# A change to a kernel

A Trainium2 kernel in raw Bass for eight cores. Each change is traced through the code before it is run; then its result is given, and at the end why.

## The inputs

The reference program's inputs, by name, type and shape, before any split over the cores:

~~~text
L0_attn_x: float32 [8, 2048, 1024]
L0_attn_Wq: float32 [1024, 1024]
L0_attn_Wk: float32 [1024, 1024]
L0_attn_Wv: float32 [1024, 1024]
L0_attn_Wo: float32 [1024, 1024]
L0_attn_gamma: float32 [1024]
L0_attn_beta: float32 [1024]
L0_attn_Wg1: float32 [1024, 64]
L0_attn_Wg2: float32 [64, 1024]
L0_ffn_W: float32 [1024, 1024]
L0_ffn_b: float32 [1024]
L0_ffn_lora_down: float32 [4, 100]
L0_ffn_lora_up: float32 [50, 4]
L0_ffn_down_aux: float32 [100, 1024]
L0_ffn_up_aux: float32 [1024, 50]
~~~

## The kernel

This version passes the check below. Parts that the changes do not touch are left out, as marked.

~~~python
import numpy as np
import ml_dtypes
import concourse.bass as bass
import concourse.mybir as mybir
from concourse.bass_utils import run_bass_kernel_spmd
F32 = mybir.dt.float32
BF16 = mybir.dt.bfloat16
I32 = mybir.dt.int32
AF = mybir.ActivationFunctionType
ALU = mybir.AluOpType
T = 2048
E = 1024
H = 16
DH = 64
CH = 128
NCH = T // CH
NPAIR = H // 2
NTILE = T // 128
# ... lines 19 to 26 stand in the diff
def A(ten, row0, col0, dims, rowcount=None):
    stride = ten.shape[1]
    if rowcount is None:
        rowcount = ten.shape[0] - row0
    return bass.AP(ten, row0 * stride + col0, [[stride, rowcount]] + list(dims))
# ... lines 32 to 39 left out
def _consts():
# ... lines 41 to 63 left out
        lamcb[0:64, p * DH:(p + 1) * DH] = lamc[2 * p]
        lamcb[64:128, p * DH:(p + 1) * DH] = lamc[2 * p + 1]
# ... lines 66 to 115 stand in the diff
    dx = nc.dram_tensor("x", [T, E], F32, kind="ExternalInput").ap()
    dxt = nc.dram_tensor("xt", [NB * 128, 2048], F32, kind="ExternalInput").ap()
    dws = [nc.dram_tensor(n, [E, E], F32, kind="ExternalInput").ap()
# ... lines 119 to 133 left out
    off = {}
    def mk(name, shape, dt, at=None):
        nonlocal cur
        size = shape[1] * (2 if dt == BF16 else 4)
        if at is None:
            cur = (cur + 63) // 64 * 64
            at = cur
            cur += size
        off[name] = at
        return nc.alloc_sbuf_tensor_at(name, shape, dt, offset=at)
    WS = [mk(n, [128, 8192], BF16) for n in ("WQ", "WK", "WV", "WF", "WO")]
    WG1 = mk("WG1", [128, 1024], BF16)
    WG2 = mk("WG2", [128, 512], BF16)
    RING = [mk(f"RING{i}", [128, 1024], F32) for i in range(NRING)]
    XN = [mk(f"XN{i}", [128, 1024], BF16) for i in range(2)]
    XNT = [mk(f"XNT{i}", [128, 2048], BF16) for i in range(2)]
    QT = [mk(f"QT{i}", [128, 2048], BF16) for i in range(2)]
# ... lines 151 to 158 stand in the diff
    KTM = mk("KTM", [128, 1024], BF16)
# ... lines 160 to 166 stand in the diff
    LAMKB = mk("LAMKB", [128, 1024], BF16)
    LAMCB = mk("LAMCB", [128, 512], BF16)
    IDB = mk("IDB", [128, 128], BF16)
# ... lines 170 to 203 stand in the diff
    s_out = [sem(f"ring{i}_stored") for i in range(NRING)]
    s_last = sem("last_stored")
    s_id = sem("ident_loaded")
# ... lines 207 to 216 stand in the diff
    s_kv0 = sem("kv_zeroed")
# ... lines 218 to 224 stand in the diff
    s_ktm = sem("ktm_stored")
    s_o = sem("o_summed")
# ... lines 227 to 235 stand in the diff
    LOADS = [("x", t) for t in range(4)]
    LOADS += [("w", w, k) for w in (WQ, WK, WV, WF) for k in range(8)]
    LOADS += [("x", 4), ("x", 5)]
    LOADS += [("w", WO, k) for k in range(8)]
    for b in range(NB):
        LOADS += [("r", b, 0), ("r", b, 1)]
        if 2 * b + 7 < NTILE:
            LOADS += [("x", 2 * b + 6), ("x", 2 * b + 7)]
    RPOS = {e: n for n, e in enumerate(LOADS)}
    def loaded(e):
# ... lines 246 to 290 stand in the diff
            sp.wait_ge(s_res, 4 * b + 2 * h + 2)
            n = RPOS[("r", b, h)]
            sp.dma_start(out=dy[b * 128:(b + 1) * 128, h * 1024:(h + 1) * 1024],
                         in_=RING[n % NRING][:]).then_inc(s_out[n % NRING], 16)
        nout = [0] * NRING
        for n, e in enumerate(LOADS):
            i = n % NRING
            if n >= NRING:
                old = LOADS[n - NRING]
                if old[0] == "x":
                    sp.wait_ge(s_xn, old[1] + 1)
                elif old[0] == "r":
                    store(old[1], old[2])
# ... lines 304 to 310 stand in the diff
                src = dx[e[1] * 128:(e[1] + 1) * 128, :]
            elif e[0] == "r":
                src = dxt[e[1] * 128:(e[1] + 1) * 128, e[2] * 1024:(e[2] + 1) * 1024]
            else:
                src = dws[e[1]][e[2] * 128:(e[2] + 1) * 128, :]
            sp.dma_start(out=RING[i][:], in_=src).then_inc(s_ring[i], 16)
# ... lines 317 to 328 left out
        for c in range(2):
            for u in range(2):
                n = RPOS[("r", b, u)]
                sp.wait_ge(s_res, 4 * b + 2 * c + u + 1)
                sp.dma_start(
                    out=bass.AP(dy.tensor, b * 128 * 2048 + u * 1024 + c * 128,
                                [[2048, 128], [256, 4], [1, 128]]),
                    in_=A(RING[n % NRING], 0, c * 128, [[256, 4], [1, 128]])).then_inc(s_last, 16)
        for i in range(NRING):
            if nout[i]:
# ... lines 339 to 387 stand in the diff
                                  op0=ALU.mult).then_inc(s_half, 1)
            elif kind == "wf":
                k, h = st[1], st[2]
                dve.wait_ge(*loaded(("w", WF, k)))
# ... lines 392 to 414 stand in the diff
                    dve.wait_ge(s_m, 4 * 16)
                dve.wait_ge(s_s, 2 * g + w + 1)
                if g >= 1:
                    dve.wait_ge(s_o, g)
                dve.tensor_tensor(out=SAB[:, w * 1024:(w + 1) * 1024], in0=PS[:],
                                  in1=MASKT[:, w * 1024:(w + 1) * 1024],
# ... lines 421 to 453 stand in the diff
                dve.wait_ge(*summed(st))
# ... lines 455 to 461 stand in the diff
                c, u = st[1], st[2]
                n = 4 * (NB - 1) + 2 * c + u
# ... lines 464 to 490 stand in the diff
                for i in range(8):
                    act.wait_ge(s_u, 8 * w + i + 1)
                    act.activation(out=dst[i // 4][:, (i % 4) * 512:(i % 4 + 1) * 512],
                                   in_=BANK[i], func=AF.Silu).then_inc(s_ua, 1)
# ... lines 495 to 517 stand in the diff
                if kind == "Q" and u == 0:
# ... lines 519 to 576 stand in the diff
                    pe.wait_ge(*cast_done(w, k))
                    for i in range(8):
                        b, u = i // 4, i % 4
                        if k == 0 and w == WQ and u == 0:
                            pe.wait_ge(s_xte, 2 * b + 2)
                        if k == 0 and w != WQ:
                            pe.wait_ge(s_ua, 8 * (w - 1) + i + 1)
                        if w == WV:
                            c, n = u // 2, u % 2
                            mm = pe.matmul(
# ... lines 587 to 590 left out
                        else:
                            for j in range(2):
                                oc = 2 * u + j
                                mm = pe.matmul(
                                    BANK[i][:, j * 256:(j + 1) * 256],
                                    WS[w][:, k * 1024 + oc * 128:k * 1024 + (oc + 1) * 128],
                                    XNT[b][:, k * 256:(k + 1) * 256],
                                    start=(k == 0 and j == 0), stop=(k == 7 and j == 1))
                        if k == 7:
                            mm.then_inc(s_u, 1)
            elif kind == "lp":
# ... lines 602 to 620 stand in the diff
                b = st[1]
# ... lines 622 to 628 stand in the diff
            elif kind == "gd":
                b, d = st[1], st[2]
# ... lines 631 to 642 stand in the diff
                m0.then_inc(s_u, 1)
                m1.then_inc(s_u, 1)
            elif kind in ("Q", "K", "F", "O"):
                b, u = st[1], st[2]
                w = {"Q": WQ, "K": WK, "F": WF, "O": WO}[kind]
# ... lines 648 to 654 stand in the diff
                    pe.wait_ge(s_y, 2 * b + 2)
                if kind == "Q" and u == 0:
                    pe.wait_ge(s_xte, 2 * b + 2)
# ... lines 658 to 664 stand in the diff
                mm.then_inc(s_u, 1)
            elif kind == "V":
                b, u = st[1], st[2]
# ... lines 668 to 674 stand in the diff
                mm.then_inc(s_u, 1)
            elif kind == "OL":
                c, u = st[1], st[2]
                pe.wait_ge(*bank_free(st))
                pe.wait_ge(s_y, 2 * (NB - 1) + c + 1)
# ... lines 680 to 686 stand in the diff
                mm.then_inc(s_u, 1)
            elif kind == "s":
                g, w = st[1], st[2]
                b, c = g // 2, g % 2
                pe.wait_ge(*stored("Q", b, 2 * w + 1))
                pe.wait_ge(*stored("K", b, 2 * w + 1))
                if g == 0 and w == 0:
                    pe.wait_ge(s_ua, 20)
                else:
                    pe.wait_ge(s_mk, 2 * g + w)
                for i in range(4):
                    col = (4 * w + i) * 256 + c * 128
                    for r in range(2):
                        mm = pe.matmul(PS[:, r * 512 + i * 128:r * 512 + (i + 1) * 128],
                                       KT[b % 2][r * 64:(r + 1) * 64, col:col + 128],
# ... lines 702 to 719 left out
            elif kind == "sv":
# ... lines 721 to 724 left out
                for p in range(8):
                    for r in range(2):
                        col = (p // 4) * 1024 + r * 512 + (p % 4) * 128
                        mm = pe.matmul(PO[:, r * 512 + p * 64:r * 512 + (p + 1) * 64],
                                       SAB[:, col:col + 128],
                                       VO[b % 2][:, c * 1024 + (2 * p + r) * 64:
                                                 c * 1024 + (2 * p + r + 1) * 64],
                                       start=False, stop=(p == 7))
                mm.then_inc(s_o, 1)
# ... lines 734 to 759 stand in the diff
                for k in range(8):
                    cast(st[1], k)
            elif kind == "small":
                pool.wait_ge(s_c, 7 * 16)
                pool.tensor_copy(out=DAUXB[:], in_=DAUXL[:]).then_inc(s_sm, 1)
                pool.tensor_copy(out=LDB[:], in_=LDL[:]).then_inc(s_sm, 1)
                pool.tensor_copy(out=LUPB[:], in_=LUPL[:]).then_inc(s_sm, 1)
                for i in range(2):
                    pool.tensor_copy(out=A(WG1, 0, i * 64, [[128, 8], [1, 64]]),
                                     in_=A(WG1L, 0, 0, [[64, 8], [1, 64]])).then_inc(s_sm, 1)
                pool.tensor_copy(out=WG2[:], in_=WG2L[:]).then_inc(s_sm, 1)
# ... lines 771 to 777 stand in the diff
                if g == 0:
                    pool.wait_ge(s_m, 4 * 16)
                if g >= 2:
                    pool.wait_ge(s_o, g - 1)
                pool.tensor_tensor(out=A(QH[g % 2], 0, 0, [[128, 8], [1, 128]]),
# ... lines 783 to 800 stand in the diff
                                   op=ALU.add).then_inc(s_res, 1)
            elif kind == "OL":
# ... lines 803 to 809 stand in the diff
                                   op=ALU.add).then_inc(s_res, 1)
# ... lines 811 to 818 left out
def kernel(L0_attn_x, L0_attn_Wq, L0_attn_Wk, L0_attn_Wv, L0_attn_Wo,
# ... lines 820 to 847 left out
    xt = np.ascontiguousarray(
# ... lines 849 to 854 left out
~~~

## The check

Each version is built for the chip and then run in the instruction-level simulator with its race detector on. The run must end, and the outputs must be finite and agree with the reference within bounds. A version can fail by a data race, a semaphore race, a deadlock, NaN or inf, wrong values, a read of memory that it has not written, or a refusal by the build. The simulator fills memory that was never written with NaN and refuses most reads of bytes that still belong to an earlier tile. The race detector takes semaphore waits and drains, with what follows from them, as order. Queue order serves between TensorE's matmuls and transposes, except in the row-tile case below; on another engine it does not order a compute instruction's write after an earlier compute instruction's read, whatever the distance. It also counts as data races, when nothing orders them, two engines on one PSUM bank and 32-partition quadrant, reads included; two matmuls from different row tiles of one tiling mode into one bank and quadrant; and two Pool instructions in which different Q7 cores both read or both write the same 16 partitions, the cores being counted from each operand's start partition. A wait on an engine's compute instruction covers its earlier compute instructions. Most reads of SBUF or PSUM bytes last written under another tensor's name are refused, padding included.

## Change 1, to the kernel above

~~~diff
--- before.py
+++ after.py
@@ -19,8 +19,6 @@
 TB = 256
 NB = T // TB
 EPS = 1e-5
-SEED = float(0x5F3759DF)
-NEWTON = 3
 NRING = 8
 WQ, WK, WV, WF, WO = range(5)
 BF = np.dtype(ml_dtypes.bfloat16)
@@ -66,50 +64,69 @@
     return dict(
         maskt=maskt.astype(BF), lamqb=lamqb.astype(BF), lamkb=lamkb.astype(BF),
         lamcb=lamcb.astype(BF), identb=np.eye(128, dtype=BF))
+def block_steps(b, fill):
+    g, h, t = 2 * b, 2 * b + 1, 2 * b + 4
+    at = {i: [] for i in range(-1, 20)}
+    after_o = max(fill.index(("O", b - 1, 3)), 7)
+    after_f = fill.index(("F", b, 3))
+    at[-1] += [("t1", b), ("s", g, 0)]
+    at[0] += [("s", g, 1), ("kt", g)]
+    if b == 1:
+        at[1] += [("nt", 1)]
+        at[3] += [("gd", b, 0)]
+        at[4] += [("gd", b, 1)]
+    else:
+        at[1] += [("gd", b, 0)]
+        at[3] += [("gd", b, 1)]
+    at[2] += [("qkv", g), ("sv", g), ("kvm", g), ("ost", g), ("kvd", g + 1)]
+    if b == 1:
+        at[2] += [("y", 1)]
+    at[4] += [("qh", h)]
+    at[7] += [("no", g)]
+    at[after_o] += [("nt", g), ("s", h, 0)]
+    at[after_o + 1] += [("s", h, 1), ("kt", h), ("y", g)]
+    at[after_o + 2] += [("qkv", h)]
+    at[after_o + 3] += [("sv", h), ("kvm", h), ("ost", h), ("kvd", h + 1)]
+    if t < NTILE:
+        at[5] += [("xst", t)]
+        at[6] += [("xn", t), ("xst", t + 1)]
+        at[8] += [("xn", t + 1)]
+        at[max(after_f + 1, 14)] += [("xt", t)]
+        at[max(after_f + 2, 16)] += [("xt", t + 1)]
+    at[16] += [("no", h), ("qh", g + 2)]
+    at[17] += [("nt", h)]
+    at[18] += [("y", h)]
+    s = list(at[-1])
+    for i, u in enumerate(fill):
+        s.append(u)
+        s += at[i]
+    return s
 def make_steps():
-    s = []
-    for t in range(4):
-        s.append(("xst", t))
-    s += [("xn", 0), ("xn", 1), ("xt", 0), ("xn", 2), ("xt", 1), ("xn", 3), ("xt", 2), ("xt", 3)]
-    for w in (WQ, WK, WV):
-        s.append(("stream", w))
-    s += [("small",), ("lp", 0), ("lp", 1), ("lm", 0), ("lm", 1)]
-    s += [("t1", 0), ("gd", 0, 0), ("gd", 0, 1), ("pre", 0), ("s", 0, 0), ("wf", 0, 0), ("wf", 0, 1),
-          ("s", 0, 1), ("qkv", 0), ("kt", 0), ("wf", 1, 0), ("wf", 1, 1), ("sv", 0), ("kvm", 0),
-          ("pre", 1), ("wf", 2, 0), ("wf", 2, 1), ("s", 1, 0), ("no", 0), ("wf", 3, 0), ("wf", 3, 1),
-          ("s", 1, 1), ("qkv", 1), ("kt", 1), ("nt", 0), ("sv", 1), ("kvm", 1), ("wf", 4, 0),
-          ("wf", 4, 1), ("wf", 5, 0), ("wf", 5, 1), ("no", 1), ("wf", 6, 0), ("wf", 6, 1), ("nt", 1),
-          ("wf", 7, 0), ("wf", 7, 1), ("xst", 4), ("xn", 4), ("xst", 5), ("F", 0, 0), ("F", 0, 1),
-          ("xn", 5), ("F", 0, 2), ("F", 0, 3), ("xt", 4), ("xt", 5)]
+    s = [("xst", 0), ("xst", 1), ("xn", 0), ("xst", 2), ("xt", 0), ("xn", 1), ("xst", 3), ("xt", 1),
+         ("xn", 2), ("xt", 2), ("xn", 3), ("xt", 3)]
+    s += [("stream", WQ), ("small",), ("stream", WK), ("qh", 0), ("kvd", 0), ("stream", WV)]
+    s += [("lp", 0), ("lp", 1), ("t1", 0), ("s", 0, 0), ("lm", 0), ("lm", 1), ("gd", 0, 0),
+          ("s", 0, 1), ("kt", 0), ("gd", 0, 1), ("qkv", 0), ("wf", 0, 0), ("wf", 0, 1), ("sv", 0),
+          ("kvm", 0), ("ost", 0), ("kvd", 1), ("qh", 1), ("wf", 1, 0), ("wf", 1, 1), ("s", 1, 0),
+          ("wf", 2, 0), ("wf", 2, 1), ("wf", 3, 0), ("wf", 3, 1), ("s", 1, 1), ("kt", 1), ("no", 0),
+          ("wf", 4, 0), ("wf", 4, 1), ("nt", 0), ("qkv", 1), ("sv", 1), ("kvm", 1), ("ost", 1),
+          ("kvd", 2), ("qh", 2), ("y", 0), ("xst", 4), ("wf", 5, 0), ("wf", 5, 1), ("wf", 6, 0),
+          ("wf", 6, 1), ("xn", 4), ("xst", 5), ("wf", 7, 0), ("wf", 7, 1), ("xn", 5), ("F", 0, 0),
+          ("F", 0, 1), ("no", 1), ("F", 0, 2), ("F", 0, 3), ("xt", 4), ("xt", 5)]
     s += [("cast", WO, k) for k in range(8)]
-    for b in range(1, NB - 1):
-        g, h, t = 2 * b, 2 * b + 1, 2 * b + 4
-        more = t < NTILE
-        s += [("t1", b), ("pre", g), ("s", g, 0), ("Q", b + 1, 0), ("s", g, 1), ("qkv", g), ("kt", g),
-              ("gd", b, 0), ("Q", b + 1, 1), ("gd", b, 1), ("Q", b + 1, 2), ("sv", g), ("kvm", g),
-              ("Q", b + 1, 3), ("K", b + 1, 0), ("K", b + 1, 1), ("no", g), ("K", b + 1, 2),
-              ("K", b + 1, 3)]
-        s += [("O", b - 1, u) for u in range(4)]
-        s += [("nt", g), ("pre", h), ("F", b, 0), ("s", h, 0), ("F", b, 1), ("s", h, 1), ("qkv", h),
-              ("kt", h)]
-        if more:
-            s += [("xst", t), ("xn", t)]
-        s += [("F", b, 2), ("F", b, 3), ("sv", h), ("kvm", h)]
-        if more:
-            s += [("xt", t)]
-        s += [("V", b + 1, 0), ("V", b + 1, 1)]
-        if more:
-            s += [("xst", t + 1), ("xn", t + 1)]
-        s += [("no", h), ("V", b + 1, 2), ("nt", h), ("V", b + 1, 3)]
-        if more:
-            s += [("xt", t + 1)]
+    def four(kind, b):
+        return [(kind, b, u) for u in range(4)]
+    s += block_steps(1, four("Q", 2) + four("K", 2) + four("O", 0) + four("F", 1) + four("V", 2))
+    for b in range(2, NB - 1):
+        s += block_steps(b, four("O", b - 1) + four("F", b) + four("Q", b + 1) + four("K", b + 1)
+                         + four("V", b + 1))
     b = NB - 1
     g, h = 2 * b, 2 * b + 1
-    s += [("t1", b), ("pre", g), ("s", g, 0), ("O", b - 1, 0), ("s", g, 1), ("qkv", g), ("kt", g),
-          ("gd", b, 0), ("O", b - 1, 1), ("gd", b, 1), ("sv", g), ("kvm", g), ("pre", h), ("s", h, 0),
-          ("O", b - 1, 2), ("s", h, 1), ("qkv", h), ("no", g), ("O", b - 1, 3), ("sv", h),
-          ("F", b, 0), ("nt", g), ("F", b, 1), ("no", h), ("F", b, 2), ("F", b, 3),
-          ("OL", 0, 0), ("nt", h), ("OL", 0, 1), ("OL", 1, 0), ("OL", 1, 1)]
+    s += [("t1", b), ("s", g, 0), ("O", b - 1, 0), ("s", g, 1), ("kt", g), ("qkv", g), ("gd", b, 0),
+          ("O", b - 1, 1), ("gd", b, 1), ("sv", g), ("kvm", g), ("ost", g), ("qh", h), ("s", h, 0),
+          ("O", b - 1, 2), ("s", h, 1), ("no", g), ("O", b - 1, 3), ("F", b, 0), ("qkv", h),
+          ("sv", h), ("ost", h), ("nt", g), ("F", b, 1), ("y", g), ("F", b, 2), ("no", h),
+          ("OL", 0, 0), ("nt", h), ("F", b, 3), ("OL", 0, 1), ("y", h), ("OL", 1, 0), ("OL", 1, 1)]
     return s
 def build():
     nc = bass.Bass("TRN2", target_bir_lowering=False)
@@ -151,8 +168,8 @@
     KT = [mk(f"KT{i}", [128, 2048], BF16) for i in range(2)]
     VO = [mk(f"VO{i}", [128, 2048], BF16) for i in range(2)]
     G = mk("G", [128, 2048], BF16)
-    GG = mk("GG", [128, 2048], BF16)
-    BG = mk("BG", [128, 2048], BF16)
+    TH = mk("TH", [128, 2048], F32)
+    UN = mk("UN", [128, 1024], BF16)
     YT = mk("YT", [128, 2048], BF16)
     SAB = mk("SAB", [128, 2048], BF16)
     QH = [mk(f"QH{i}", [128, 1024], BF16) for i in range(2)]
@@ -160,7 +177,6 @@
     KVS = [mk(f"KVS{i}", [128, 512], BF16) for i in range(2)]
     KVD = mk("KVD", [128, 512], BF16)
     ON = mk("ON", [128, 1024], BF16)
-    TH = [mk(f"TH{i}", [128, 512], F32) for i in range(2)]
     SG = [mk(f"SG{i}", [128, 512], F32) for i in range(2)]
     MASKT = mk("MASKT", [128, 2048], BF16)
     LAMQB = mk("LAMQB", [128, 1024], BF16)
@@ -170,34 +186,33 @@
     T1 = mk("T1", [128, 256], BF16)
     COLS = mk("COLS", [128, 24], F32)
     HALF = mk("HALF", [128, 16], F32)
-    BST = mk("BST", [128, 12], F32)
-    MV = mk("MV", [128, 2], F32)
-    VE = mk("VE", [128, 2], F32)
-    TI = mk("TI", [128, 1], I32)
-    TN = mk("TN", [128, 1], F32)
-    RSX = [mk(f"RSX{i}", [128, 2], F32) for i in range(2)]
+    BSX = [mk(f"BSX{i}", [128, 12], F32) for i in range(2)]
+    BSO = [mk(f"BSO{i}", [128, 12], F32) for i in range(2)]
+    MVX = [mk(f"MVX{i}", [128, 2], F32) for i in range(2)]
+    RSX = [mk(f"RSX{i}", [128, 1], F32) for i in range(2)]
+    MVO = [mk(f"MVO{i}", [128, 2], F32) for i in range(2)]
     RSO = [mk(f"RSO{i}", [128, 2], F32) for i in range(2)]
+    VEX = [mk(f"VEX{i}", [128, 1], F32) for i in range(2)]
+    VEO = [mk(f"VEO{i}", [128, 1], F32) for i in range(2)]
+    EXPO = mk("EXPO", [128, 1], F32)
     LUPB = mk("LUPB", [4, 50], BF16)
     LDB = mk("LDB", [100, 4], BF16)
     LUPL = mk("LUPL", [4, 50], F32)
     LDL = mk("LDL", [100, 4], F32)
     assert cur <= 229344, f"sbuf over budget: {cur}"
-    WG1L = mk("WG1L", [128, 512], F32, at=off["TH0"])
-    WG2L = mk("WG2L", [128, 512], F32, at=off["TH1"])
+    WG1L = mk("WG1L", [128, 512], F32, at=off["TH"])
+    WG2L = mk("WG2L", [128, 512], F32, at=off["TH"] + 2048)
     DAUXL = mk("DAUXL", [100, 1024], F32, at=off["SG0"])
-    UAUXL = mk("UAUXL", [50, 1024], F32, at=off["BG"])
+    UAUXL = mk("UAUXL", [50, 1024], F32, at=off["TH"] + 4096)
     DAUXB = mk("DAUXB", [100, 1024], BF16, at=off["YT"])
     LPB = mk("LPB", [4, 1024], BF16, at=off["YT"] + 2048)
     UAUXB = mk("UAUXB", [50, 1024], BF16, at=off["G"])
     LMB = mk("LMB", [50, 1024], BF16, at=off["G"] + 2048)
-    PU = [nc.alloc_psum_tensor(f"pu{i}", [128, 512], F32) for i in range(2)]
+    PR = [nc.alloc_psum_tensor(f"pr{i}", [128, 512], F32) for i in range(4)]
     PS = nc.alloc_psum_tensor("ps", [128, 1024], F32)
-    PT = nc.alloc_psum_tensor("pt", [128, 512], F32)
-    PKV = nc.alloc_psum_tensor("pkv", [128, 512], F32)
     PO = nc.alloc_psum_tensor("po", [128, 1024], F32)
-    PTB = PT[:].bitcast(BF16)
-    BANK = [PU[0][:], PU[1][:], PS[:, 0:512], PS[:, 512:1024], PT[:], PKV[:],
-            PO[:, 0:512], PO[:, 512:1024]]
+    BANK = [PR[0][:], PR[1][:], PS[:, 0:512], PS[:, 512:1024],
+            PR[2][:], PR[3][:], PO[:, 0:512], PO[:, 512:1024]]
     def sem(name):
         return nc.alloc_semaphore(name)
     s_ring = [sem(f"ring{i}_loaded") for i in range(NRING)]
@@ -207,10 +222,16 @@
     s_c = sem("small_loaded")
     s_m = sem("mask_loaded")
     s_half = sem("halves_ready")
-    s_dn = sem("dve_small_done")
+    s_bst = sem("bn_stats_done")
+    s_expo = sem("exponent_set")
+    s_xmv = sem("x_mean_var")
+    s_xve = sem("x_var_eps")
+    s_ove = sem("o_var_eps")
     s_xrs = sem("x_rstd")
     s_xn = sem("xn_ready")
-    s_t = sem("transposed")
+    s_xt = sem("xn_transposed")
+    s_kt = sem("k_transposed")
+    s_nt = sem("o_transposed")
     s_xte = sem("xnt_stored")
     s_cast = sem("w_cast")
     s_sm = sem("small_cast")
@@ -218,7 +239,6 @@
     s_u = sem("unit_summed")
     s_ua = sem("unit_stored_act")
     s_ud = sem("unit_stored_dve")
-    s_aff = sem("gate_affine")
     s_qh = sem("qh_scaled")
     s_s = sem("scores_summed")
     s_mk = sem("scores_masked")
@@ -227,9 +247,11 @@
     s_kvm = sem("kv_summed")
     s_kvd = sem("kv_decayed")
     s_kv = sem("kv_ready")
+    s_omv = sem("o_mean_var")
     s_ors = sem("o_rstd")
+    s_onm = sem("o_neg_mean_rstd")
     s_no = sem("o_normed")
-    s_ym = sem("y_scaled")
+    s_un = sem("o_affine")
     s_y = sem("y_ready")
     s_res = sem("residual_added")
     STEPS = make_steps()
@@ -246,45 +268,44 @@
         return s_ring[RPOS[e] % NRING], 16 * (RPOS[e] // NRING + 1)
     def slot(e):
         return RING[RPOS[e] % NRING]
-    UNITS = []
+    TURNS = []
     for st in STEPS:
-        if st[0] in ("Q", "K", "V", "F", "O", "OL", "lp", "lm", "wf", "t1"):
-            UNITS.append(st)
+        if st[0] in ("Q", "K", "V", "F", "O", "OL", "lp", "lm", "wf", "t1", "xt", "kt", "nt", "kvm"):
+            TURNS.append(st)
         elif st[0] == "gd":
-            UNITS += [st + (0,), st + (1,)]
-    UPOS = {u: n for n, u in enumerate(UNITS)}
-    BY_DVE = ("O", "OL", "wf")
-    STORED = {}
-    na, nd = 24, 0
-    for u in UNITS:
-        if u[0] in BY_DVE:
+            TURNS += [st + (0,), st + (1,)]
+    TURN = {u: n for n, u in enumerate(TURNS)}
+    OTHER = {"xt": s_xte, "kt": s_ktm, "nt": s_un, "kvm": s_kv}
+    SUM, EMPTIED = {}, {}
+    na, nd, nu = 24, 0, 24
+    for u in TURNS:
+        if u[0] in OTHER:
+            EMPTIED[u] = (OTHER[u[0]], u[1] + 1)
+            continue
+        nu += 1
+        SUM[u] = nu
+        if u[0] in ("O", "OL", "wf"):
             nd += 1
-            STORED[u] = (s_ud, nd)
+            EMPTIED[u] = (s_ud, nd)
         else:
             na += 1
-            STORED[u] = (s_ua, na)
+            EMPTIED[u] = (s_ua, na)
+    def bank(u):
+        return PR[TURN[u] % 4]
+    def bank16(u):
+        return PR[TURN[u] % 4][:].bitcast(BF16)
     def summed(u):
-        return s_u, 24 + UPOS[u] + 1
+        return s_u, SUM[u]
     def bank_free(u):
-        n = UPOS[u]
-        return STORED[UNITS[n - 2]] if n >= 2 else (s_ua, 17 + n)
+        n = TURN[u]
+        return EMPTIED[TURNS[n - 4]] if n >= 8 else (s_ua, (17, 18, 21, 22)[n % 4])
     def stored(kind, b, u):
         if kind in "QKV" and b < 2:
             return s_ua, 8 * "QKV".index(kind) + 4 * b + u + 1
-        return STORED[(kind, b, u)]
-    TSTEPS = [st for st in STEPS if st[0] in ("xt", "kt", "nt")]
-    TPOS = {st: n for n, st in enumerate(TSTEPS)}
+        return EMPTIED[(kind, b, u)]
     CASTS = [(w, k) for w in (WQ, WK, WV, WO) for k in range(8)]
     def cast_done(w, k):
         return s_cast, CASTS.index((w, k)) + 1
-    def t_free(st):
-        n = TPOS[st]
-        if n == 0:
-            return None
-        if n == 4:
-            return s_ua, 21
-        kind, i = TSTEPS[n - 1]
-        return ({"xt": s_xte, "kt": s_ktm, "nt": s_ym}[kind], i + 1)
     def sp_program(sp):
         sp.dma_start(out=IDB[:], in_=didb).then_inc(s_id, 16)
         def store(b, h):
@@ -304,7 +325,7 @@
                     nout[i] += 1
                     sp.wait_ge(s_out[i], 16 * nout[i])
                 elif old[1] == WF:
-                    sp.wait_ge(*STORED[("wf", old[2], 1)])
+                    sp.wait_ge(*EMPTIED[("wf", old[2], 1)])
                 else:
                     sp.wait_ge(*cast_done(old[1], old[2]))
             if e[0] == "x":
@@ -339,49 +360,40 @@
                 sp.wait_ge(s_out[i], 16 * nout[i])
         sp.wait_ge(s_last, 64)
     def dve_program(dve):
-        dn = 0
-        def small(ins):
-            nonlocal dn
-            ins.then_inc(s_dn, 1)
-            dn += 1
-            dve.wait_ge(s_dn, dn)
-        def rstd(rs):
-            y = rs[:, 0:1]
-            small(dve.bn_aggr(out=MV[:], in_=BST[:]))
-            dve.tensor_scalar(out=VE[:, 1:2], in0=MV[:, 1:2], scalar1=EPS, scalar2=-0.5,
-                              op0=ALU.add, op1=ALU.mult)
-            small(dve.tensor_scalar(out=VE[:, 0:1], in0=MV[:, 1:2], scalar1=EPS, scalar2=None,
-                                    op0=ALU.add))
-            small(dve.tensor_scalar(out=TI[:], in0=VE[:, 0:1].bitcast(I32), scalar1=1, scalar2=None,
-                                    op0=ALU.logical_shift_right))
-            small(dve.tensor_scalar(out=y.bitcast(I32), in0=TI[:], scalar1=-1.0, scalar2=SEED,
-                                    op0=ALU.mult, op1=ALU.add))
-            for _ in range(NEWTON):
-                small(dve.scalar_tensor_tensor(out=TN[:], in0=y, scalar=VE[:, 1:2], in1=y,
-                                               op0=ALU.mult, op1=ALU.mult))
-                small(dve.scalar_tensor_tensor(out=y, in0=TN[:], scalar=1.5, in1=y,
-                                               op0=ALU.add, op1=ALU.mult))
-            return dve.scalar_tensor_tensor(out=rs[:, 1:2], in0=MV[:, 0:1], scalar=-1.0, in1=y,
-                                            op0=ALU.mult, op1=ALU.mult)
-        def x_stats(t):
-            dve.wait_ge(*loaded(("x", t)))
-            src = slot(("x", t))
-            dve.bn_stats(out=BST[:, 0:6], in_=src[:, 0:512])
-            small(dve.bn_stats(out=BST[:, 6:12], in_=src[:, 512:1024]))
-            if t >= 2:
-                dve.wait_ge(s_xn, t - 1)
-            rstd(RSX[t % 2]).then_inc(s_xrs, 1)
-        def o_stats(g):
-            dve.wait_ge(s_o, g + 1)
-            dve.bn_stats(out=BST[:, 0:6], in_=PO[:, 0:512])
-            small(dve.bn_stats(out=BST[:, 6:12], in_=PO[:, 512:1024]))
-            if g >= 2:
-                dve.wait_ge(s_no, g - 1)
-            rstd(RSO[g % 2]).then_inc(s_ors, 1)
+        nst = 0
+        def mean_var(lo, hi, bst, mv):
+            nonlocal nst
+            dve.bn_stats(out=bst[:, 0:6], in_=lo)
+            dve.bn_stats(out=bst[:, 6:12], in_=hi).then_inc(s_bst, 1)
+            nst += 1
+            dve.wait_ge(s_bst, nst)
+            return dve.bn_aggr(out=mv[:], in_=bst[:])
         for st in STEPS:
             kind = st[0]
             if kind == "xst":
-                x_stats(st[1])
+                t = st[1]
+                src = slot(("x", t))
+                dve.wait_ge(*loaded(("x", t)))
+                if t >= 2:
+                    dve.wait_ge(s_xmv, t - 1)
+                    dve.wait_ge(s_xn, t - 1)
+                mean_var(src[:, 0:512], src[:, 512:1024], BSX[t % 2], MVX[t % 2]).then_inc(s_xmv, 1)
+            elif kind == "xn":
+                t = st[1]
+                dve.wait_ge(s_xmv, t + 1)
+                dve.wait_ge(s_xrs, t + 1)
+                if t >= 2:
+                    dve.wait_ge(s_xt, t - 1)
+                dve.tensor_scalar(out=XN[t % 2][:], in0=slot(("x", t))[:],
+                                  scalar1=MVX[t % 2][:, 0:1], scalar2=RSX[t % 2][:],
+                                  op0=ALU.subtract, op1=ALU.mult).then_inc(s_xn, 1)
+            elif kind == "ost":
+                g = st[1]
+                dve.wait_ge(s_o, g + 1)
+                if g >= 2:
+                    dve.wait_ge(s_omv, g - 1)
+                    dve.wait_ge(s_onm, g - 1)
+                mean_var(PO[:, 0:512], PO[:, 512:1024], BSO[g % 2], MVO[g % 2]).then_inc(s_omv, 1)
             elif kind == "small":
                 dve.wait_ge(s_c, 7 * 16)
                 dve.tensor_scalar(out=HALF[:], in0=COLS[:, 8:24], scalar1=0.5, scalar2=None,
@@ -392,23 +404,7 @@
                 dve.wait_ge(*summed(st))
                 dve.tensor_tensor(out=WS[WF][:, k * 1024 + h * 512:k * 1024 + (h + 1) * 512],
                                   in0=slot(("w", WF, k))[:, h * 512:(h + 1) * 512],
-                                  in1=PU[UPOS[st] % 2][:], op=ALU.add).then_inc(s_ud, 1)
-            elif kind == "gd":
-                b, d = st[1], st[2]
-                if b == 0 and d == 0:
-                    dve.wait_ge(s_half, 1)
-                for r in range(2):
-                    dve.wait_ge(*STORED[("gd", b, d, r)])
-                    for i in range(2):
-                        oc = 4 * d + 2 * i + r
-                        for half, dst in ((0, GG), (8, BG)):
-                            ins = dve.tensor_scalar(
-                                out=dst[:, oc * 256:(oc + 1) * 256],
-                                in0=TH[r][:, i * 256:(i + 1) * 256],
-                                scalar1=HALF[:, half + oc:half + oc + 1],
-                                scalar2=HALF[:, half + oc:half + oc + 1],
-                                op0=ALU.mult, op1=ALU.add)
-                    ins.then_inc(s_aff, 1)
+                                  in1=bank(st)[:], op=ALU.add).then_inc(s_ud, 1)
             elif kind == "s":
                 g, w = st[1], st[2]
                 if g == 0 and w == 0:
@@ -421,33 +417,29 @@
                                   op=ALU.mult).then_inc(s_mk, 1)
             elif kind == "kt":
                 g = st[1]
-                dve.wait_ge(s_t, TPOS[st] + 1)
+                dve.wait_ge(s_kt, g + 1)
                 if g >= 1:
                     dve.wait_ge(s_kvm, g)
-                dve.tensor_tensor(out=KTM[:], in0=PTB, in1=LAMKB[:],
+                dve.tensor_tensor(out=KTM[:], in0=bank16(st), in1=LAMKB[:],
                                   op=ALU.mult).then_inc(s_ktm, 1)
             elif kind == "kvm":
                 g = st[1]
                 dve.wait_ge(s_kvm, g + 1)
                 dve.wait_ge(s_kvd, g + 1)
-                dve.tensor_tensor(out=KVS[(g + 1) % 2][:], in0=KVD[:], in1=PKV[:],
+                dve.tensor_tensor(out=KVS[(g + 1) % 2][:], in0=KVD[:], in1=bank(st)[:],
                                   op=ALU.add).then_inc(s_kv, 1)
-                o_stats(g)
-            elif kind == "sv" and st[1] == NCH - 1:
-                o_stats(NCH - 1)
-            elif kind == "nt":
+            elif kind == "y":
                 g = st[1]
                 b, c = g // 2, g % 2
-                dve.wait_ge(s_t, TPOS[st] + 1)
-                dve.wait_ge(s_aff, 4 * b + 4)
+                dve.wait_ge(s_un, g + 1)
+                dve.wait_ge(*EMPTIED[("gd", b, 1, 1)])
                 if b >= 1 and c == 0:
                     dve.wait_ge(*summed(("O", b - 1, 3)))
-                y = A(YT, 0, c * 128, [[256, 8], [1, 128]])
-                dve.tensor_tensor(out=y, in0=PTB, in1=A(GG, 0, c * 128, [[256, 8], [1, 128]]),
-                                  op=ALU.mult).then_inc(s_ym, 1)
-                dve.wait_ge(s_ym, g + 1)
-                dve.tensor_tensor(out=y, in0=y, in1=A(BG, 0, c * 128, [[256, 8], [1, 128]]),
-                                  op=ALU.add).then_inc(s_y, 1)
+                dve.scalar_tensor_tensor(
+                    out=A(YT, 0, c * 128, [[256, 8], [1, 128]]),
+                    in0=A(TH, 0, c * 128, [[256, 8], [1, 128]]), scalar=1.0,
+                    in1=A(UN, 0, 0, [[128, 8], [1, 128]]),
+                    op0=ALU.add, op1=ALU.mult).then_inc(s_y, 1)
             elif kind == "O":
                 b, u = st[1], st[2]
                 n = 4 * b + u
@@ -455,7 +447,7 @@
                 dve.wait_ge(*stored("F", b, u))
                 if n >= 2:
                     dve.wait_ge(s_res, n - 1)
-                dve.tensor_tensor(out=SG[n % 2][:], in0=PU[UPOS[st] % 2][:],
+                dve.tensor_tensor(out=SG[n % 2][:], in0=bank(st)[:],
                                   in1=G[:, u * 512:(u + 1) * 512],
                                   op=ALU.mult).then_inc(s_ud, 1)
             elif kind == "OL":
@@ -464,27 +456,17 @@
                 dve.wait_ge(*summed(st))
                 dve.wait_ge(*stored("F", NB - 1, 2 * u + 1))
                 dve.wait_ge(s_res, n - 1)
-                dve.tensor_tensor(out=SG[n % 2][:], in0=PU[UPOS[st] % 2][:],
+                dve.tensor_tensor(out=SG[n % 2][:], in0=bank(st)[:],
                                   in1=A(G, 0, u * 1024 + c * 128, [[256, 4], [1, 128]]),
                                   op=ALU.mult).then_inc(s_ud, 1)
     def act_program(act):
-        def store_v(dst, b, u, bank):
-            act.activation(out=VO[b % 2][:, u * 512:(u + 1) * 512], in_=bank,
-                           func=AF.Silu).then_inc(s_ua, 1)
         for st in STEPS:
             kind = st[0]
-            if kind == "xn":
+            if kind == "xt":
                 t = st[1]
-                act.wait_ge(s_xrs, t + 1)
-                if t >= 2:
-                    act.wait_ge(s_t, TPOS[("xt", t - 2)] + 1)
-                act.activation(out=XN[t % 2][:], in_=slot(("x", t))[:], func=AF.Identity,
-                               bias=RSX[t % 2][:, 1:2], scale=RSX[t % 2][:, 0:1]).then_inc(s_xn, 1)
-            elif kind == "xt":
-                t = st[1]
-                act.wait_ge(s_t, TPOS[st] + 1)
+                act.wait_ge(s_xt, t + 1)
                 act.activation(out=A(XNT[t // 2 % 2], 0, t % 2 * 128, [[256, 8], [1, 128]]),
-                               in_=PTB, func=AF.Copy).then_inc(s_xte, 1)
+                               in_=bank16(st), func=AF.Copy).then_inc(s_xte, 1)
             elif kind == "stream":
                 w = st[1]
                 dst = (QT, KT, VO)[w]
@@ -495,23 +477,26 @@
             elif kind == "lp":
                 act.wait_ge(*summed(st))
                 act.activation(out=LPB[0:4, st[1] * 512:(st[1] + 1) * 512],
-                               in_=PU[UPOS[st] % 2][0:4, :], func=AF.Copy).then_inc(s_ua, 1)
+                               in_=bank(st)[0:4, :], func=AF.Copy).then_inc(s_ua, 1)
             elif kind == "lm":
                 act.wait_ge(*summed(st))
                 act.activation(out=LMB[0:50, st[1] * 512:(st[1] + 1) * 512],
-                               in_=PU[UPOS[st] % 2][0:50, :], func=AF.Copy).then_inc(s_ua, 1)
+                               in_=bank(st)[0:50, :], func=AF.Copy).then_inc(s_ua, 1)
             elif kind == "t1":
                 act.wait_ge(*summed(st))
-                act.activation(out=T1[:], in_=PU[UPOS[st] % 2][:, 0:256],
+                act.activation(out=T1[:], in_=bank(st)[:, 0:256],
                                func=AF.Copy).then_inc(s_ua, 1)
             elif kind == "gd":
                 b, d = st[1], st[2]
+                if b == 0 and d == 0:
+                    act.wait_ge(s_sm, 7)
+                if b >= 1 and d == 0:
+                    act.wait_ge(s_y, 2 * b)
                 for r in range(2):
                     act.wait_ge(*summed(st + (r,)))
-                    if 4 * b + 2 * d >= 2:
-                        act.wait_ge(s_aff, 4 * b + 2 * d + r - 1)
-                    act.activation(out=TH[r][:], in_=PU[UPOS[st + (r,)] % 2][:], func=AF.Tanh,
-                                   scale=0.5).then_inc(s_ua, 1)
+                    act.activation(out=A(TH, 0, (4 * d + r) * 256, [[512, 2], [1, 256]]),
+                                   in_=A(bank(st + (r,)), 0, 0, [[256, 2], [1, 256]]),
+                                   func=AF.Tanh, scale=0.5).then_inc(s_ua, 1)
             elif kind in ("Q", "K"):
                 b, u = st[1], st[2]
                 act.wait_ge(*summed(st))
@@ -519,58 +504,74 @@
                     act.wait_ge(s_qh, 2 * b - 2)
                 dst = QT if kind == "Q" else KT
                 act.activation(out=dst[b % 2][:, u * 512:(u + 1) * 512],
-                               in_=PU[UPOS[st] % 2][:], func=AF.Silu).then_inc(s_ua, 1)
+                               in_=bank(st)[:], func=AF.Silu).then_inc(s_ua, 1)
             elif kind == "V":
                 b, u = st[1], st[2]
                 act.wait_ge(*summed(st))
                 act.activation(out=VO[b % 2][:, u * 512:(u + 1) * 512],
-                               in_=PU[UPOS[st] % 2][:], func=AF.Silu).then_inc(s_ua, 1)
+                               in_=bank(st)[:], func=AF.Silu).then_inc(s_ua, 1)
             elif kind == "F":
                 b, u = st[1], st[2]
                 act.wait_ge(*summed(st))
                 if b >= 1:
-                    act.wait_ge(*STORED[("O", b - 1, u)])
+                    act.wait_ge(*EMPTIED[("O", b - 1, u)])
                 if b == 0 and u == 0:
                     act.wait_ge(s_c, 7 * 16)
                 for i in range(2):
                     oc = 2 * u + i
                     ins = act.activation(out=G[:, oc * 256:(oc + 1) * 256],
-                                         in_=PU[UPOS[st] % 2][:, i * 256:(i + 1) * 256],
+                                         in_=bank(st)[:, i * 256:(i + 1) * 256],
                                          func=AF.Silu, bias=COLS[:, oc:oc + 1])
                 ins.then_inc(s_ua, 1)
             elif kind == "no":
                 g = st[1]
-                act.wait_ge(s_ors, g + 1)
+                act.wait_ge(s_onm, g + 1)
                 if g >= 1:
-                    act.wait_ge(s_t, TPOS[("nt", g - 1)] + 1)
+                    act.wait_ge(s_nt, g)
                 act.activation(out=ON[:], in_=A(PO, 0, 0, [[64, 8], [512, 2], [1, 64]]),
                                func=AF.Identity, bias=RSO[g % 2][:, 1:2],
                                scale=RSO[g % 2][:, 0:1]).then_inc(s_no, 1)
+            elif kind == "nt":
+                g = st[1]
+                act.wait_ge(s_nt, g + 1)
+                if g == 0:
+                    act.wait_ge(s_half, 1)
+                if g >= 1:
+                    act.wait_ge(s_y, g)
+                for f in range(8):
+                    ins = act.activation(out=UN[:, f * 128:(f + 1) * 128],
+                                         in_=bank16(st)[:, f * 128:(f + 1) * 128],
+                                         func=AF.Identity, bias=HALF[:, 8 + f:9 + f],
+                                         scale=HALF[:, f:f + 1])
+                ins.then_inc(s_un, 1)
     def pe_program(pe):
-        def transposes(src, n, step):
+        def transposes(st, src):
             for f in range(8):
-                mm = pe.matmul(PTB[:, f * 128:(f + 1) * 128], src(f), IDB[:],
+                mm = pe.matmul(bank16(st)[:, f * 128:(f + 1) * 128], src(f), IDB[:],
                                start=(f == 0), stop=(f == 7), is_transpose=True)
-            mm.then_inc(s_t, 1)
+            return mm
         for st in STEPS:
             kind = st[0]
-            if kind in TPOS_KINDS and t_free(st):
-                pe.wait_ge(*t_free(st))
             if kind == "xt":
                 t = st[1]
                 if t == 0:
                     pe.wait_ge(s_id, 16)
+                if t >= 4:
+                    pe.wait_ge(*bank_free(st))
                 pe.wait_ge(s_xn, t + 1)
-                transposes(lambda f: XN[t % 2][:, f * 128:(f + 1) * 128], t, st)
+                transposes(st, lambda f: XN[t % 2][:, f * 128:(f + 1) * 128]).then_inc(s_xt, 1)
             elif kind == "kt":
                 g = st[1]
                 b, c = g // 2, g % 2
+                pe.wait_ge(*bank_free(st))
                 pe.wait_ge(*stored("K", b, 3))
-                transposes(lambda f: KT[b % 2][:, f * 256 + c * 128:f * 256 + (c + 1) * 128], g, st)
+                transposes(st, lambda f: KT[b % 2][:, f * 256 + c * 128:f * 256 + (c + 1) * 128]
+                           ).then_inc(s_kt, 1)
             elif kind == "nt":
                 g = st[1]
+                pe.wait_ge(*bank_free(st))
                 pe.wait_ge(s_no, g + 1)
-                transposes(lambda f: ON[:, f * 128:(f + 1) * 128], g, st)
+                transposes(st, lambda f: ON[:, f * 128:(f + 1) * 128]).then_inc(s_nt, 1)
             elif kind == "stream":
                 w = st[1]
                 for k in range(8):
@@ -602,19 +603,19 @@
                 h = st[1]
                 pe.wait_ge(*bank_free(st))
                 pe.wait_ge(s_sm, 7)
-                pe.matmul(PU[UPOS[st] % 2][0:4, :], LDB[:], DAUXB[:, h * 512:(h + 1) * 512],
+                pe.matmul(bank(st)[0:4, :], LDB[:], DAUXB[:, h * 512:(h + 1) * 512],
                           start=True, stop=True).then_inc(s_u, 1)
             elif kind == "lm":
                 h = st[1]
                 pe.wait_ge(*bank_free(st))
-                pe.wait_ge(*STORED[("lp", h)])
-                pe.matmul(PU[UPOS[st] % 2][0:50, :], LUPB[:], LPB[:, h * 512:(h + 1) * 512],
+                pe.wait_ge(*EMPTIED[("lp", h)])
+                pe.matmul(bank(st)[0:50, :], LUPB[:], LPB[:, h * 512:(h + 1) * 512],
                           start=True, stop=True).then_inc(s_u, 1)
             elif kind == "wf":
                 k, h = st[1], st[2]
                 pe.wait_ge(*bank_free(st))
-                pe.wait_ge(*STORED[("lm", k // 4)])
-                pe.matmul(PU[UPOS[st] % 2][:], LMB[:, k * 128:(k + 1) * 128],
+                pe.wait_ge(*EMPTIED[("lm", k // 4)])
+                pe.matmul(bank(st)[:], LMB[:, k * 128:(k + 1) * 128],
                           UAUXB[:, h * 512:(h + 1) * 512],
                           start=True, stop=True).then_inc(s_u, 1)
             elif kind == "t1":
@@ -622,7 +623,7 @@
                 pe.wait_ge(*bank_free(st))
                 pe.wait_ge(s_xte, 2 * b + 2)
                 for k in range(8):
-                    mm = pe.matmul(PU[UPOS[st] % 2][:, 0:256], WG1[:, k * 128:(k + 1) * 128],
+                    mm = pe.matmul(bank(st)[:, 0:256], WG1[:, k * 128:(k + 1) * 128],
                                    XNT[b % 2][:, k * 256:(k + 1) * 256],
                                    start=(k == 0), stop=(k == 7))
                 mm.then_inc(s_u, 1)
@@ -631,12 +632,12 @@
                 u0, u1 = st + (0,), st + (1,)
                 pe.wait_ge(*bank_free(u0))
                 pe.wait_ge(*bank_free(u1))
-                pe.wait_ge(*STORED[("t1", b)])
+                pe.wait_ge(*EMPTIED[("t1", b)])
                 for i in range(2):
-                    m0 = pe.matmul(PU[UPOS[u0] % 2][:, i * 256:(i + 1) * 256],
+                    m0 = pe.matmul(bank(u0)[:, i * 256:(i + 1) * 256],
                                    WG2[0:64, (2 * d + i) * 128:(2 * d + i + 1) * 128], T1[0:64, :],
                                    start=(i == 0), stop=(i == 1), tile_position=(0, 0))
-                    m1 = pe.matmul(PU[UPOS[u1] % 2][:, i * 256:(i + 1) * 256],
+                    m1 = pe.matmul(bank(u1)[:, i * 256:(i + 1) * 256],
                                    WG2[64:128, (2 * d + i) * 128:(2 * d + i + 1) * 128],
                                    T1[64:128, :],
                                    start=(i == 0), stop=(i == 1), tile_position=(64, 0))
@@ -648,7 +649,7 @@
                 src = YT if kind == "O" else XNT[b % 2]
                 pe.wait_ge(*bank_free(st))
                 if kind == "F" and b == 0 and u == 0:
-                    pe.wait_ge(*STORED[("wf", 7, 1)])
+                    pe.wait_ge(*EMPTIED[("wf", 7, 1)])
                 if kind == "O" and b == 0 and u == 0:
                     pe.wait_ge(*cast_done(WO, 7))
                 if kind == "O" and u == 0:
@@ -658,7 +659,7 @@
                 for j in range(2):
                     oc = 2 * u + j
                     for k in range(8):
-                        mm = pe.matmul(PU[UPOS[st] % 2][:, j * 256:(j + 1) * 256],
+                        mm = pe.matmul(bank(st)[:, j * 256:(j + 1) * 256],
                                        WS[w][:, k * 1024 + oc * 128:k * 1024 + (oc + 1) * 128],
                                        src[:, k * 256:(k + 1) * 256],
                                        start=(j == 0 and k == 0), stop=(j == 1 and k == 7))
@@ -668,7 +669,7 @@
                 c, n = u // 2, u % 2
                 pe.wait_ge(*bank_free(st))
                 for k in range(8):
-                    mm = pe.matmul(PU[UPOS[st] % 2][:],
+                    mm = pe.matmul(bank(st)[:],
                                    XNT[b % 2][:, k * 256 + c * 128:k * 256 + (c + 1) * 128],
                                    WS[WV][:, k * 1024 + n * 512:k * 1024 + (n + 1) * 512],
                                    start=(k == 0), stop=(k == 7))
@@ -680,7 +681,7 @@
                 for j in range(4):
                     oc = 4 * u + j
                     for k in range(8):
-                        mm = pe.matmul(PU[UPOS[st] % 2][:, j * 128:(j + 1) * 128],
+                        mm = pe.matmul(bank(st)[:, j * 128:(j + 1) * 128],
                                        WS[WO][:, k * 1024 + oc * 128:k * 1024 + (oc + 1) * 128],
                                        YT[:, k * 256 + c * 128:k * 256 + (c + 1) * 128],
                                        start=(j == 0 and k == 0), stop=(j == 3 and k == 7))
@@ -734,26 +735,24 @@
             elif kind == "kvm":
                 g = st[1]
                 b, c = g // 2, g % 2
+                pe.wait_ge(*bank_free(st))
                 pe.wait_ge(s_ktm, g + 1)
-                if g == 0:
-                    pe.wait_ge(s_ua, 22)
-                else:
-                    pe.wait_ge(s_kv, g)
                 for p in range(8):
                     for r in range(2):
                         h = 2 * p + r
-                        mm = pe.matmul(PKV[r * 64:(r + 1) * 64, p * 64:(p + 1) * 64],
+                        mm = pe.matmul(bank(st)[r * 64:(r + 1) * 64, p * 64:(p + 1) * 64],
                                        KTM[:, h * 64:(h + 1) * 64],
                                        VO[b % 2][:, c * 1024 + h * 64:c * 1024 + (h + 1) * 64],
                                        start=(p == 0), stop=(p == 7), tile_position=(0, 64 * r))
                 mm.then_inc(s_kvm, 1)
-    TPOS_KINDS = ("xt", "kt", "nt")
     def pool_program(pool):
         def cast(w, k):
             pool.wait_ge(*loaded(("w", w, k)))
             pool.tensor_copy(out=WS[w][:, k * 1024:(k + 1) * 1024],
                              in_=slot(("w", w, k))[:]).then_inc(s_cast, 1)
         pool.memset(KVS[0][:], 0.0).then_inc(s_kv0, 1)
+        pool.memset(EXPO[:], -0.5).then_inc(s_expo, 1)
+        pool.wait_ge(s_expo, 1)
         for st in STEPS:
             kind = st[0]
             if kind == "stream":
@@ -771,7 +770,31 @@
                 pool.tensor_copy(out=UAUXB[:], in_=UAUXL[:]).then_inc(s_sm, 1)
             elif kind == "cast":
                 cast(st[1], st[2])
-            elif kind == "pre":
+            elif kind == "xst":
+                t = st[1]
+                pool.wait_ge(s_xmv, t + 1)
+                if t >= 2:
+                    pool.wait_ge(s_xn, t - 1)
+                pool.tensor_scalar(out=VEX[t % 2][:], in0=MVX[t % 2][:, 1:2], scalar1=EPS,
+                                   scalar2=None, op0=ALU.add).then_inc(s_xve, 1)
+                pool.wait_ge(s_xve, t + 1)
+                pool.tensor_tensor(out=RSX[t % 2][:], in0=VEX[t % 2][:], in1=EXPO[:],
+                                   op=ALU.pow).then_inc(s_xrs, 1)
+            elif kind == "ost":
+                g = st[1]
+                pool.wait_ge(s_omv, g + 1)
+                if g >= 2:
+                    pool.wait_ge(s_no, g - 1)
+                pool.tensor_scalar(out=VEO[g % 2][:], in0=MVO[g % 2][:, 1:2], scalar1=EPS,
+                                   scalar2=None, op0=ALU.add).then_inc(s_ove, 1)
+                pool.wait_ge(s_ove, g + 1)
+                pool.tensor_tensor(out=RSO[g % 2][:, 0:1], in0=VEO[g % 2][:], in1=EXPO[:],
+                                   op=ALU.pow).then_inc(s_ors, 1)
+                pool.wait_ge(s_ors, g + 1)
+                pool.tensor_scalar(out=RSO[g % 2][:, 1:2], in0=MVO[g % 2][:, 0:1],
+                                   scalar1=RSO[g % 2][:, 0:1], scalar2=-1.0,
+                                   op0=ALU.mult, op1=ALU.mult).then_inc(s_onm, 1)
+            elif kind == "qh" and st[1] < NCH:
                 g = st[1]
                 b, c = g // 2, g % 2
                 pool.wait_ge(*stored("Q", b, 3))
@@ -783,18 +806,19 @@
                                    in0=A(QT[b % 2], 0, c * 128, [[256, 8], [1, 128]]),
                                    in1=A(LAMQB, 0, 0, [[128, 8], [1, 128]]),
                                    op=ALU.mult).then_inc(s_qh, 1)
+            elif kind == "kvd" and st[1] < NCH - 1:
+                g = st[1]
                 if g == 0:
                     pool.wait_ge(s_kv0, 1)
                 else:
                     pool.wait_ge(s_kv, g)
-                if g < NCH - 1:
-                    pool.tensor_tensor(out=KVD[:], in0=KVS[g % 2][:], in1=LAMCB[:],
-                                       op=ALU.mult).then_inc(s_kvd, 1)
+                pool.tensor_tensor(out=KVD[:], in0=KVS[g % 2][:], in1=LAMCB[:],
+                                   op=ALU.mult).then_inc(s_kvd, 1)
             elif kind == "O":
                 b, u = st[1], st[2]
                 n = 4 * b + u
                 e = ("r", b, u // 2)
-                pool.wait_ge(*STORED[st])
+                pool.wait_ge(*EMPTIED[st])
                 pool.wait_ge(*loaded(e))
                 acc = slot(e)[:, (u % 2) * 512:(u % 2 + 1) * 512]
                 pool.tensor_tensor(out=acc, in0=acc, in1=SG[n % 2][:],
@@ -803,7 +827,7 @@
                 c, u = st[1], st[2]
                 n = 4 * (NB - 1) + 2 * c + u
                 e = ("r", NB - 1, u)
-                pool.wait_ge(*STORED[st])
+                pool.wait_ge(*EMPTIED[st])
                 pool.wait_ge(*loaded(e))
                 acc = A(slot(e), 0, c * 128, [[256, 4], [1, 128]])
                 pool.tensor_tensor(out=acc, in0=acc, in1=A(SG[n % 2], 0, 0, [[128, 4], [1, 128]]),
~~~

### Trace

1. The hunks, in order.
- SEED and NEWTON go; `block_steps` and a new `make_steps` reorder PE, ACT, DVE and Pool and split `pre` into `qh`/`kvd`, statistics into `xst`/`ost`, and add `y`.
- SBUF: GG, BG, two TH of 2 KiB, and the BST/MV/VE/TI/TN scratch go; TH (8192 B), UN (2048 B) and small doubled tiles come. WG1L, WG2L and UAUXL alias TH.
- PSUM: PU, PT, PKV become PR[0..3]. Semaphores are split per kind.
- UNITS/UPOS/STORED become TURNS/TURN/EMPTIED/SUM over four banks.
- DVE: `xn` arrives, Newton goes, one `y` instruction replaces two.
- ACT: `xn` leaves, `nt` writes UN, `gd` writes TH.
- PE: the bank of every turn comes from `bank` or `bank16`. Pool: `pow` makes the rstd.

2. Space. PR is 4 banks, PS 2, PO 2: eight in all. The large SBUF tiles go from 12288 B to 10240 B, so the total shrinks. UAUXL at TH+4096 takes 4096 B and ends at TH+8192, the end of TH.

3. Does the four-bank rotation start correctly? TURNS begins xt0..xt3 (n=0..3), lp0 4, lp1 5, t1 6, lm0 7, lm1 8, gd(0,0) 9 and 10, kt0 11, gd(0,1) 12 and 13. BANK[0,1,4,5] are PR0..PR3; the WV stream stores them at s_ua 17, 18, 21, 22, which is the tuple `(17, 18, 21, 22)[n % 4]` used for n=4..7. For n=8, lm1 waits for lp0. Before that, stream WQ writes PR0/PR1 after s_xte>=2 and PR2/PR3 (i=4,5) after `s_xte, 2 * b + 2` = 4, so xt0..xt3 have been read. Closed.

4. Do the counts agree? s_u starts at 24 and skips xt, kt, nt, kvm, whose PE code raises s_xt, s_kt, s_nt, s_kvm instead. s_ua after 24: lp0 25, lp1 26, t1 27, lm0 28, lm1 29, gd 30 to 33, in ACT's own step order. The others are s_xte t+1, s_ktm g+1, s_un g+1, s_kv g+1, each raised by the instruction that last reads the bank.

5. Could two row tiles meet in one bank? gd's m0 and m1 take consecutive turns, so different banks, and both `bank_free` waits stand before them. Any later reuse waits for the ACT read. The kvm column halves lie in different quadrants. Transposes begin with `start=(f == 0)`, and each matmul group starts with a flag; the Trainium skill's PSUM page says that this clears the bits of the whole bank over the quadrants written, so old bits from another kind of turn do no harm.

6. Can the steps deadlock? PE, ACT, DVE and Pool walk STEPS in one order, so it is enough that each wait among them names an earlier step or an upstream engine of the same step. Block 1: nt1 at slot 1, y1 at 2, gd(1,0) at 3 wanting s_y 2; O(0,0) at 8 wants s_y 2; after_o=11, so nt2 at 11, y2 at 12 wanting O(0,3); sv3 at 14; no3 at 16. Block 4: after_o=max(3,7)=7; no8 is appended to slot 7 before nt8; y8 at 8; gd(4,0) at 1 wants s_y 8, which is y7 at slot 18 of block 3. Last block: y14 after O(6,3), OL(0,0) wants s_y 15 and F(7,1); OL(0,1) follows F(7,3). qh runs 0,1,2, then 2b+1 and 2b+2, to 15. kvd runs to 14; kvm14 wants s_kvd 15, met by kvd14 from block 6.

7. The ring: x4 is load 36, reusing WF0's slot, x5 is 37, reusing WF1's. xst4 comes after wf 4 and xst5 after wf 6, so both are free. WO7 (45) reuses x5's slot, and xn5 precedes the casts. x10 (56) comes after r20 (54), which needs O(0,1) from block 1; xst10 is in block 3. No cycle.

8. x statistics. Is BSX rewritten under a reader? xst t waits `s_xmv, t - 1`, the aggr of t-2. MVX is read by xn t-2 and by Pool; `s_xn, t - 1` covers xn, and xn had waited for s_xrs, after Pool's read. RAW on DVE goes through s_bst and `s_xmv, t + 1`; some such order is needed because the Trainium skill's VectorE page warns that its drain does not make such a read safe. XN waits s_xt t-1. First trips: xst2 needs xn0, xn2 needs xt0; both come earlier. The SP slot wait on s_xn also covers the bn_stats reads before it on DVE.

9. Pool. VEX, RSX: s_xn t-1 orders the reuse; s_xve and s_expo order the reads. `ost`: s_no g-1 orders RSO and VEO reuse; s_ors precedes the second RSO column; ACT `no` waits s_onm. DVE's MVO reuse waits s_onm g-1, Pool's last read. All start at partition 0, so the cores agree. Operands are SBUF only. Whether `pow` is accepted in a Pool tensor_tensor, the Trainium skill does not say; nothing printed speaks against it.

10. PO: ost reads it after s_o g+1; `no` reads it only after s_onm, so DVE and ACT never share its banks in time. qkv and sv now stand adjacent for some chunks, g=15 among them; the older last block also had no visible wait ordering the pair of g=15, and sv uses all 128 rows, not another row tile of the same mode.

11. TH and UN. WG1L, WG2L, UAUXL are read by Pool up to s_sm 7, and ACT waits 7 before gd(0,0). Columns (4d+r)*256 plus i*512 are oc=4d+2i+r: all eight written before y. Rewriting waits `s_y, 2 * b`. UN is rewritten after s_y g, read after s_un g+1. (tanh+1)*(on*HALF[f]+HALF[8+f]) equals the old GG, BG form. YT's aliases DAUXB and LPB were last read by lp and lm, before gd, which y waits for. UAUXB and LMB under G end with wf 7, which F(0,0) awaits.

12. LAMCB: kvd0 follows qh0 on Pool, which waits `s_m, 4 * 16`. LAMKB: kt0 follows s(0,0) on DVE, likewise. HALF on ACT: s_half at g=0. XNT: xt(2b+4) stands after F(b,3) in every block (slot 16 in block 1, 14 later), so its readers are past.

13. Weighing: no failure was found. The riskiest new access is the TH overlay, closed by `act.wait_ge(s_sm, 7)` and `act.wait_ge(s_y, 2 * b)`; next is bank rotation, closed by `bank_free`. The remaining doubt is `pow` and the unseen qkv waits. The forecast is a pass.

Verdict before the run: it passes the check (chance of passing: 83 in 100).

### Result

The version passed the check. It also gave the right result on a Trainium2 chip.

## Why change 1 passed

A near version failed with a data race:

~~~text
PsumBankConflict: PSUM bank conflict (core 0): PE WRITE(pr2) and the earlier Activation READ(pr2) both use PSUM bank 2, partitions 0-31, and nothing orders them: the earlier instruction is Activation instruction #3 and engine PE is only synchronized with Activation instructions through #2.
Prior Instruction I-1453 : ACT Activation out=[dt.bfloat16@XNT1_61_set:[[2048, 128], [256, 8], [1, 128]]] in=[dt.bfloat16@pr2_set:[[1024, 128], [1, 1024]], 0, 1, 0] func=ActivationFunctionType.Copy  update:S[xnt_stored]++1
[cut]
~~~

From that version to this one:

~~~diff
--- before.py
+++ after.py
@@ -212,5 +212,6 @@
     PS = nc.alloc_psum_tensor("ps", [128, 1024], F32)
     PO = nc.alloc_psum_tensor("po", [128, 1024], F32)
-    BANK = [p[:] for p in PR] + [PS[:, 0:512], PS[:, 512:1024], PO[:, 0:512], PO[:, 512:1024]]
+    BANK = [PR[0][:], PR[1][:], PS[:, 0:512], PS[:, 512:1024],
+            PR[2][:], PR[3][:], PO[:, 0:512], PO[:, 512:1024]]
     def sem(name):
         return nc.alloc_semaphore(name)
@@ -298,5 +299,5 @@
     def bank_free(u):
         n = TURN[u]
-        return EMPTIED[TURNS[n - 4]] if n >= 8 else (s_ua, 16 + n % 4 + 1)
+        return EMPTIED[TURNS[n - 4]] if n >= 8 else (s_ua, (17, 18, 21, 22)[n % 4])
     def stored(kind, b, u):
         if kind in "QKV" and b < 2:
@@ -692,5 +693,5 @@
                 pe.wait_ge(*stored("K", b, 2 * w + 1))
                 if g == 0 and w == 0:
-                    pe.wait_ge(s_ua, 22)
+                    pe.wait_ge(s_ua, 20)
                 else:
                     pe.wait_ge(s_mk, 2 * g + w)
~~~

The place most easily broken is the handover of the four rotating banks from the first transposes to the WQ stream. xt0 to xt3 take turns 0 to 3, hence PR0 to PR3, and ACT reads each bank as it raises s_xte to 1, 2, 3, 4. The WQ stream waits for s_xte only at k == 0 and u == 0: `pe.wait_ge(s_xte, 2 * b + 2)`, 2 for i=0 and 4 for i=4.

The new BANK list puts PR0, PR1 at i=0, 1 and PR2, PR3 at i=4, 5, so each PR bank is written after its transpose was read; i=2, 3 are PS halves, unused so far. The constants follow that list: the WV stores reach s_ua 17, 18, 21, 22 for PR0 to PR3 and 20 for PS.

The near version listed PR0 to PR3 at i=0 to 3. PR2 was then written with only s_xte 2 awaited. The message agrees: ACT instruction #3, storing to XNT1 and raising xnt_stored (xt2), read pr2, while PE was ordered only through #2. The PE instruction is cut; it is likely the first WQ matmul into i=2. The rule, two engines on one bank and quadrant, is in the message and the Trainium skill's PSUM page. The near version on a chip: not run.

The trace in hindsight. The forecast was right. Step 3 decided it: it placed PR0/PR1 behind s_xte 2 and PR2/PR3 behind s_xte 4, exactly the difference from the near version, and checked the tuple against the WV store counts. Step 13 ranked the TH overlay above bank rotation, though rotation is where the near version broke. 

Step 9 left open whether Pool accepts `pow` in a tensor_tensor; the check and the chip run settle that for this use. Step 10 rested on the left-out qkv lines; the pass shows that no race was reported there in this step order, but not which line provides the order.

To carry over. When PSUM banks are pooled across phases with a fixed bank list, check for each list position that the wait already in force there covers the last reader of the bank now placed at it, and recount every constant derived from that list.
